# A change to a kernel

A Trainium2 kernel in raw Bass. Each change is traced through the code before it is run; then its result is given, and at the end why.

## The inputs

From the reference program:

~~~python
kernel_name = 'mk_sandwich_d1_jaxref_r8_4e29d8'
~~~

The reference program's inputs, by name, type and shape:

~~~text
L0_attn_x: float32 [16, 512, 128]
L0_attn_ln_w: float32 [4, 128]
L0_attn_ln_b: float32 [4, 128]
L0_attn_log_dt: float32 [4, 128]
L0_attn_A_re_log: float32 [4, 128, 32]
L0_attn_A_im: float32 [4, 128, 32]
L0_attn_C_re: float32 [4, 128, 32]
L0_attn_C_im: float32 [4, 128, 32]
L0_attn_D_skip: float32 [4, 128]
L0_attn_W_out: float32 [4, 256, 128]
L0_attn_b_out: float32 [4, 256]
L0_ffn_w1: float32 [8, 512, 128]
L0_ffn_w2: float32 [8, 128, 256]
L0_ffn_router_w: float32 [8, 128]
~~~

## The kernel

This version passes the check below. Parts that the changes do not touch are left out, as marked.

~~~python
import concourse.bass as bass
from concourse import mybir
from contextlib import ExitStack
P = 128
NL, H, N = 4, 128, 32
B, L = 16, 512
J = L // P
TILES = J * B
CHUNK = 16
CHUNKS = TILES // CHUNK
QUADS = TILES // 4
E, I = 8, 256
NA, NB = 16, 32
GROUP = 8
GROUPS = H // GROUP
SLOTS = 4
KPAD = 128
KROW = KPAD + L
EPS = 1e-5
F32 = mybir.dt.float32
ALU = mybir.AluOpType
ACT = mybir.ActivationFunctionType
AX = mybir.AxisListType
TWO_PI = 6.283185307179586
TWO_PI_HI = 6.28125
TWO_PI_LO = TWO_PI - TWO_PI_HI
ROUND = 12582912.0
PI = 3.1415925
class Steps:
    def __init__(self, eng, sem, base=0):
        self.eng, self.sem, self.base, self.n = eng, sem, base, 0
    def done(self, ins):
        ins.then_inc(self.sem, 1)
        self.n += 1
    def after(self):
        self.eng.wait_ge(self.sem, self.base + self.n)
def build(nc, x, a_re_log, a_im, c_re, c_im, log_dt, d_skip, ln_w, ln_b, w_out, b_out, w1, w2, router, out):
    kd = nc.dram_tensor("kernels_dram", [NL, H, KROW], F32)
    ctx = ExitStack()
    with ctx:
        def sb(name, shape):
            return ctx.enter_context(nc.sbuf_tensor(name, shape, F32))
        def sem(name):
            return ctx.enter_context(nc.semaphore(name))
        bank = [ctx.enter_context(nc.psum_tensor(f"bank{i}", [P, 512], F32)) for i in range(8)]
        hres = sb("hres", [P, TILES, H])
        zbuf = sb("zbuf", [P, TILES * H])
        ybuf = sb("ybuf", [P, TILES, H])
        toep = sb("toep", [P, SLOTS, GROUP, L])
        z_conv = zbuf[:, :].rearrange("p (h t) -> p h t", h=H)
        z_tok = zbuf[:, :].rearrange("p (t h) -> p t h", h=H)
        toep_flat = toep[:, :, :, :].rearrange("p s g l -> p (s g l)")
        ln_tmp = sb("ln_tmp", [P, CHUNK, H])
        stats = sb("stats", [P, CHUNK, 6])
        mean = sb("mean", [P, CHUNK])
# ... lines 56 to 58 left out
        rstd = sb("rstd", [P, CHUNK])
        neg_half = sb("neg_half", [P, CHUNK])
        lnw = sb("lnw", [P, NL + 1, H])
        lnb = sb("lnb", [P, NL + 1, H])
        ident = sb("ident", [P, P])
        wo = sb("wo", [P, NL, 2 * H])
        wo_cur = sb("wo_cur", [P, 2 * H])
        bo = sb("bo", [P, NL, 2])
        bo_half = sb("bo_half", [P, NL, 2])
        bo_cur = sb("bo_cur", [P, 2])
        glu_work = sb("glu_work", [P, 4, 2, 512])
        g_act = glu_work[:, 0].rearrange("p s (t n) -> p s t n", t=4)
        g_tanh, g_lin, g_out = glu_work[:, 1], glu_work[:, 2], glu_work[:, 3]
        half_pi = sb("half_pi", [P, 1])
        one_col = sb("one_col", [P, 1])
        par = sb("par", [P, 6, H])
        sm = sb("sm", [P, 16, H])
        d_row = glu_work[:].rearrange("p a b n -> p (a b n)").rearrange("p (h b) -> p h b", h=H)
        d_in = sb("d_in", [NL, H])
        d_sel = sb("d_sel", [P, NL, NA])
        iota = sb("iota", [P, NB + NA])
        def big(buf, at, n):
            return buf[:, at:at + H * n].rearrange("p (h n) -> p h n", h=H)
# ... lines 82 to 86 left out
        q_ang = big(ybuf_flat, 2 * H * NA, NB)
# ... lines 88 to 92 left out
        p_t1 = big(toep_flat, 4 * H * NA, NA)
        p_t2 = big(toep_flat, 5 * H * NA, NA)
        cp_blk = toep_flat[:, 4 * H * NA:6 * H * NA].rearrange("p (s k c l a) -> p s k c l a", s=2, k=2, c=16, l=NL)
        k_sb = q_ang[0:NL * NA]
        zeros = ln_tmp[:, 0:4, :]
        w1_sb = toep_flat[:, 10240:11264].rearrange("p (s n) -> p s n", s=2)
        w2_sb = toep_flat[:, 11264:11776].rearrange("p (s c n) -> p s c n", s=2, c=2)
        router_sb = sb("router_sb", [P, E])
        route = toep_flat[:, 0:12 * TILES * E].rearrange("p (k t e) -> p k t e", k=12, e=E)
        rank = sb("rank", [P, E])
        gate_act = toep_flat[:, 11776:12800].rearrange("p (c n) -> p c n", c=2)
        inner = toep_flat[:, 8192:8192 + 2048].rearrange("p (s c n) -> p s c n", s=2, c=2)
        s_x, s_par, s_wts, s_dskip = sem("x_loaded"), sem("par_loaded"), sem("weights_loaded"), sem("dskip_loaded")
        s_const, s_iota, s_sel = sem("const_ready"), sem("iota_ready"), sem("sel_ready")
        s_dve, s_ln_dve, s_lay_dve = sem("dve_steps"), sem("ln_steps"), sem("layer_dve_steps")
        s_act, s_wo, s_bo, s_bh = sem("act_steps"), sem("wo_ready"), sem("bo_ready"), sem("bo_halved")
# ... lines 109 to 112 left out
        s_cp, s_qready, s_dpad = sem("cp_ready"), sem("q_ready"), sem("dpad_ready")
        s_blk, s_kps, s_ksb = sem("blk_staged"), sem("kernel_psum"), sem("kernel_evacuated")
        s_blk0 = sem("blk_zeroed")
        s_kd, s_kz = sem("kernels_stored"), sem("pad_stored")
        s_var, s_rstd = sem("ln_var"), sem("ln_rstd")
        s_toep = [sem(f"toep_loaded{s}") for s in range(SLOTS)]
        s_z, s_conv, s_y = sem("z_ready"), sem("conv_done"), sem("y_ready")
        s_yT, s_gelu, s_w, s_glu_in = sem("yT_done"), sem("gelu_done"), sem("w_done"), sem("glu_in")
        s_glu, s_back, s_hadd = sem("glu_done"), sem("back_done"), sem("h_added")
# ... lines 122 to 129 left out
        def _(sp):
            sp.dma_start(par[:, 0, :], a_re_log).then_inc(s_par, 16)
            for layer in range(NL):
                sp.dma_start(par[layer * N:(layer + 1) * N, 1, :],
                             bass.AP(log_dt.tensor, layer * H, [[0, N], [1, H]])).then_inc(s_par, 16)
            sp.dma_start(par[:, 2, :], a_im).then_inc(s_par, 16)
            sp.dma_start(par[:, 3, :], c_re).then_inc(s_par, 16)
            sp.dma_start(par[:, 4, :], c_im).then_inc(s_par, 16)
            sp.dma_start(d_in[:, :], d_skip).then_inc(s_dskip, 16)
            sp.dma_start(hres[:, :, :], x).then_inc(s_x, 16)
            sp.dma_start(lnw[:, 0:NL, :], bass.AP(ln_w.tensor, 0, [[0, P], [H, NL], [1, H]])).then_inc(s_wts, 16)
            sp.dma_start(lnb[:, 0:NL, :], bass.AP(ln_b.tensor, 0, [[0, P], [H, NL], [1, H]])).then_inc(s_wts, 16)
            sp.dma_start(wo[:, :, :], w_out).then_inc(s_wts, 16)
            sp.dma_start(bo[:, :, :], b_out).then_inc(s_wts, 16)
            sp.dma_start(router_sb[:, :], router).then_inc(s_wts, 16)
            sp.wait_ge(s_const, 1)
            sp.dma_start(kd[:, :, 0:KPAD].rearrange("l h k -> h l k"), zeros).then_inc(s_kz, 16)
            sp.wait_ge(s_ksb, 2 + H // 16)
            for layer in range(NL):
                sp.dma_start(kd[layer, :, KPAD:KROW].rearrange("h (a b) -> a h b", b=NB),
                             k_sb[layer * NA:(layer + 1) * NA]).then_inc(s_kd, 16)
            sp.wait_ge(s_kd, 16 * NL)
            sp.wait_ge(s_kz, 16)
            with sp.Fori(0, NL) as layer:
                with sp.Fori(0, GROUPS // SLOTS) as g:
                    for s in range(SLOTS):
                        sp.wait_ge(s_conv, layer * GROUPS + g * SLOTS + s + 1)
                        first = KPAD - (P - 1)
                        src = bass.AP(kd, layer * (H * KROW) + g * (SLOTS * GROUP * KROW)
                                      + (s * GROUP * KROW + first), [[1, P], [KROW, GROUP], [1, L]])
                        sp.dma_start(toep[:, s, :, :], src).then_inc(s_toep[s], 16)
            sp.wait_ge(s_yT, NL * TILES // 4)
            sp.dma_start(ybuf[:, :, :], x).then_inc(s_x2, 16)
            for e in range(E):
                if e >= 2:
                    sp.wait_ge(s_yexp, (e - 1) * QUADS)
                sp.dma_start(w1_sb[:, e % 2, :], w1[e, :, :]).then_inc(s_w1[e % 2], 16)
                sp.dma_start(w2_sb[:, e % 2, :, :], w2[e, :, :, :]).then_inc(s_w1[e % 2], 16)
            for c in range(CHUNKS):
                sp.wait_ge(s_res, c + 1)
                sp.dma_start(out[:, c * CHUNK:(c + 1) * CHUNK, :], z_tok[:, c * CHUNK:(c + 1) * CHUNK, :]).then_inc(s_out, 16)
            sp.wait_ge(s_out, 16 * CHUNKS)
        @block.gpsimd
        def _(pool):
            nc.gpsimd.memset(ln_tmp[:, 0:4, :], 0.0).then_inc(s_const, 1)
            nc.gpsimd.iota(iota[:, 0:NB], pattern=[[1, NB]], base=0, channel_multiplier=0,
                           allow_small_or_imprecise_dtypes=True).then_inc(s_iota, 1)
            nc.gpsimd.iota(iota[:, NB:NB + NA], pattern=[[NB, NA]], base=0, channel_multiplier=0,
                           allow_small_or_imprecise_dtypes=True).then_inc(s_iota, 1)
            nc.gpsimd.iota(rank[:, :], pattern=[[-1, E]], base=E, channel_multiplier=0,
                           allow_small_or_imprecise_dtypes=True).then_inc(s_iota, 1)
            nc.gpsimd.memset(ident[:, :], 0.0).then_inc(s_sel, 1)
            nc.gpsimd.memset(d_sel[:, :, :], 0.0).then_inc(s_sel, 1)
            nc.gpsimd.memset(neg_half[:, :], -0.5).then_inc(s_sel, 1)
            nc.gpsimd.memset(half_pi[:, :], TWO_PI / 4).then_inc(s_iota, 1)
            nc.gpsimd.memset(lnw[:, NL, :], 1.0).then_inc(s_sel, 1)
            nc.gpsimd.memset(lnb[:, NL, :], 0.0).then_inc(s_sel, 1)
            pool.wait_ge(s_sel, 5)
            nc.gpsimd.affine_select(out=ident[:, :], in_=ident[:, :], compare_op=ALU.not_equal, fill=1.0,
                                    base=0, pattern=[[-1, P]], channel_multiplier=1).then_inc(s_sel, 1)
            nc.gpsimd.affine_select(out=d_sel[:, :, :], in_=d_sel[:, :, :], compare_op=ALU.not_equal, fill=1.0,
                                    base=0, pattern=[[-NA, NL], [-1, NA]], channel_multiplier=NA).then_inc(s_sel, 1)
            pool.wait_ge(s_small, 1)
            pool.wait_ge(s_iota, 2)
            nc.gpsimd.tensor_tensor(p_mag, sm[:, 1, :].unsqueeze(2).to_broadcast([P, H, NA]),
                                    iota[:, NB:NB + NA].unsqueeze(1).to_broadcast([P, H, NA]), ALU.mult).then_inc(s_pmag, 1)
            nc.gpsimd.tensor_tensor(q_re, sm[:, 1, :].unsqueeze(2).to_broadcast([P, H, NB]),
                                    iota[:, 0:NB].unsqueeze(1).to_broadcast([P, H, NB]), ALU.mult).then_inc(s_qmag_in, 1)
            pool.wait_ge(s_cp, 1)
            nc.gpsimd.memset(cp_blk, 0.0).then_inc(s_blk0, 1)
            with pool.Fori(0, 2 * CHUNKS + NL * CHUNKS + 2 * CHUNKS) as i:
                pool.wait_ge(s_var, i + 1)
                nc.gpsimd.tensor_tensor(rstd[:, :], var[:, :], neg_half[:, :], ALU.pow).then_inc(s_rstd, 1)
        @block.scalar
        def _(act):
            A = nc.scalar.activation
            act.wait_ge(s_par, 16 * (4 + NL))
# ... lines 207 to 242 left out
            act.wait_ge(s_wts, 16 * 5)
            A(bo_half[:, :, :], bo[:, :, :], ACT.Copy, scale=0.5).then_inc(s_bh, 1)
            act.wait_ge(s_bh, 1)
            act.sem_inc(s_y, 2)
            with act.Fori(0, NL) as layer:
                for g in range(GROUPS):
                    act.wait_ge(s_conv, SLOTS + layer * GROUPS + g + 1)
                    A(ybuf[:, :, g * GROUP:(g + 1) * GROUP],
                      bank[g % 2][:, :].rearrange("p (c t) -> p t c", c=GROUP), ACT.Copy).then_inc(s_y, 1)
                A(wo_cur[:, :], wo[:, bass.ds(layer, 1), :].rearrange("p a n -> p (a n)"), ACT.Copy).then_inc(s_wo, 1)
                A(bo_cur[:, :], bo_half[:, bass.ds(layer, 1), :].rearrange("p a n -> p (a n)"), ACT.Copy).then_inc(s_bo, 1)
                act.wait_ge(s_bo, layer + 1)
                def gelu(q):
                    act.wait_ge(s_yT, layer * QUADS + q + 1)
                    ap = bank[q % 2][:, :]
                    back = bass.AP(ap.tensor, ap.offset + P - 1, [list(ap.ap[0]), [P, 4], [-1, P]])
                    A(g_act[:, q % 2, :, :], back, ACT.Gelu_apprx_tanh).then_inc(s_gelu, 1)
                def halves(q):
                    act.wait_ge(s_w, layer * QUADS + q + 1)
                    act.wait_ge(s_glu, layer * QUADS + q + 1)
                    A(g_tanh[:, q % 2, :], bank[4 + q % 2][:, :], ACT.Tanh, scale=0.5,
                      bias=bo_cur[:, 1:2]).then_inc(s_glu_in, 1)
                    A(g_lin[:, q % 2, :], bank[2 + q % 2][:, :], ACT.Identity, scale=0.5,
                      bias=bo_cur[:, 0:1]).then_inc(s_glu_in, 1)
                for q in range(QUADS + 1):
                    if q < QUADS:
                        gelu(q)
                    if q > 0:
                        halves(q - 1)
            for q in range(QUADS):
                act.wait_ge(s_z2T, q + 1)
                A(zbuf[:, q * 512:(q + 1) * 512], bank[q % 2][:, :], ACT.Copy).then_inc(s_z2sb, 1)
            act.wait_ge(s_rexp_in, 1)
# ... lines 276 to 282 left out
        @block.tensor
        def _(pe):
            MM = nc.tensor.matmul
            pe.sem_inc(s_kps, 2)
            pe.wait_ge(s_dpad, 1)
            pe.wait_ge(s_sel, 7)
            pe.wait_ge(s_qready, 1)
            with pe.Fori(0, 4) as g2:
                for s in range(2):
# ... lines 292 to 304 left out
            with pe.Fori(0, NL) as layer:
                pe.wait_ge(s_z, (layer + 1) * CHUNKS)
                for g in range(GROUPS):
                    pe.wait_ge(s_toep[g % SLOTS], (layer * (GROUPS // SLOTS) + g // SLOTS + 1) * 16)
                    pe.wait_ge(s_y, layer * GROUPS + g + 1)
                    for c in range(GROUP):
                        for d in range(J):
                            last = MM(bank[g % 2][:, c * TILES + d * B:(c + 1) * TILES],
                                      toep[:, g % SLOTS, c, d * P:(d + 1) * P],
                                      z_conv[:, g * GROUP + c, 0:TILES - d * B], start=(d == 0), stop=(d == J - 1))
                    last.then_inc(s_conv, 1)
                pe.wait_ge(s_y, 2 + (layer + 1) * GROUPS)
                pe.wait_ge(s_wo, layer + 1)
                def forward(q):
                    for t in range(4):
                        last = nc.tensor.transpose(bank[q % 2][:, t * P:(t + 1) * P], ybuf[:, q * 4 + t, :], ident[:, :])
                    last.then_inc(s_yT, 1)
                def weights(q):
                    pe.wait_ge(s_gelu, layer * QUADS + q + 1)
                    g = g_act[:, q % 2, :, :].rearrange("p a t -> p (a t)")
                    MM(bank[2 + q % 2][:, :], wo_cur[:, 0:H], g, start=True, stop=True)
                    MM(bank[4 + q % 2][:, :], wo_cur[:, H:2 * H], g, start=True, stop=True).then_inc(s_w, 1)
                def backward(q):
                    pe.wait_ge(s_glu, 2 + layer * QUADS + q + 1)
                    pe.wait_ge(s_hadd, layer * QUADS + q + 1)
                    for t in range(4):
                        last = nc.tensor.transpose(bank[6 + q % 2][:, t * P:(t + 1) * P],
                                                   g_out[:, q % 2, t * P:(t + 1) * P], ident[:, :])
                    last.then_inc(s_back, 1)
# ... lines 334 to 360 left out
                        def up(k, c):
                            pe.wait_ge(s_inner, (at + k) * 2 + c + 1)
                            z = zbuf[:, bass.ds((qc * 4 + k) * 512, 512)]
                            MM(bank[2 * c][:, :], w1_sb[:, s, c * P:(c + 1) * P], z, start=True, stop=True)
                            MM(bank[2 * c + 1][:, :], w1_sb[:, s, I + c * P:I + (c + 1) * P], z,
                               start=True, stop=True).then_inc(s_up, 1)
# ... lines 367 to 382 left out
        def _(dve):
            V = nc.vector
            TT, STT, TS = V.tensor_tensor, V.scalar_tensor_tensor, V.tensor_scalar
# ... lines 386 to 391 left out
            def turns(ang, cnt, after_count=None):
                st.done(TS(cnt, ang, 1.0 / TWO_PI, ROUND, ALU.mult, ALU.add))
                st.after()
                st.done(TS(cnt, cnt, ROUND, None, ALU.subtract))
                st.after()
                st.done(STT(ang, cnt, -TWO_PI_HI, ang, ALU.mult, ALU.add))
                st.after()
                st.done(STT(ang, cnt, -TWO_PI_LO, ang, ALU.mult, ALU.add))
                st.after()
                if after_count is not None:
                    dve.sem_inc(after_count, 1)
                return TS(ang, ang, PI, -PI, ALU.min, ALU.max)
            def over(v, n):
                return v.unsqueeze(2).to_broadcast([P, H, n])
# ... lines 406 to 415 left out
            turns(sm[:, 4, :], sm[:, 10, :]).then_inc(s_pcyc, 1)
            turns(p_ang, p_cnt).then_inc(s_pcyc, 1)
            turns(q_ang, q_cnt, s_qcyc).then_inc(s_qcyc, 1)
            dve.wait_ge(s_dskip, 16)
            st.after()
            V.tensor_copy(d_row[0:NL, :, 0:1], d_in[:, :].unsqueeze(2)).then_inc(s_dpad, 1)
            t, sin_y, sin_h, cos_y, e_re, e_im = (sm[:, k, :] for k in (3, 5, 6, 8, 12, 13))
            aim = par[:, 2, :]
            dve.wait_ge(s_exp1, 3)
# ... lines 425 to 457 left out
            st.after()
            st.done(TT(sm[:, 11, :], sm[:, 11, :], sm[:, 12, :], ALU.subtract))
            st.done(TT(sm[:, 13, :], sm[:, 13, :], sm[:, 15, :], ALU.add))
            dve.wait_ge(s_pmag_done, 1)
            dve.wait_ge(s_ptrig, 2)
            st.done(TT(p_cnt, p_cnt, p_mag, ALU.mult))
            st.done(TT(p_sin, p_sin, p_mag, ALU.mult))
# ... lines 465 to 477 left out
            with dve.Fori(0, 4) as g2:
                for s in range(2):
                    dve.wait_ge(s_kps, 2 + g2 * 2 + s + 1)
                    V.tensor_copy(k_sb[:, bass.ds((g2 * 2 + s) * 16, 16), :],
                                  bank[s][0:NL * NA, :].rearrange("p (c b) -> p c b", b=NB)).then_inc(s_ksb, 1)
            def moments(sp, tiles, chunk_no):
                for k in range(CHUNK):
                    sp.done(V.bn_stats(stats[:, k, :], tiles(k)))
                sp.after()
                sp.done(TT(mean[:, :], stats[:, :, 1], stats[:, :, 4], ALU.add))
                sp.done(TT(diff[:, :], stats[:, :, 1], stats[:, :, 4], ALU.subtract))
                sp.done(TT(m2[:, :], stats[:, :, 2], stats[:, :, 5], ALU.add))
                sp.after()
                sp.done(TS(mean[:, :], mean[:, :], 0.5, None, ALU.mult))
                sp.done(STT(diff[:, :], diff[:, :], 0.25, diff[:, :], ALU.mult, ALU.mult))
                sp.done(TS(m2[:, :], m2[:, :], 1.0 / H, EPS, ALU.mult, ALU.add))
                sp.after()
                TT(var[:, :], m2[:, :], diff[:, :], ALU.add).then_inc(s_var, 1)
                dve.wait_ge(s_rstd, chunk_no + 1)
            def layer_norm_affine(sp, tiles, chunk, which, chunk_no, signal):
                moments(sp, tiles, chunk_no)
                w = lnw[:, which, :].rearrange("p a h -> p (a h)")
                b = lnb[:, which, :].rearrange("p a h -> p (a h)")
                for k in range(CHUNK):
                    sp.done(STT(ln_tmp[:, k, :], tiles(k), mean[:, k:k + 1], w, ALU.subtract, ALU.mult))
                sp.after()
                for k in range(CHUNK):
                    dst = z_conv[:, :, bass.ds(chunk * CHUNK + k, 1)].rearrange("p h a -> p (h a)")
                    last = STT(dst, ln_tmp[:, k, :], rstd[:, k:k + 1], b, ALU.mult, ALU.add)
                    if k < CHUNK - 1:
                        sp.done(last)
                last.then_inc(signal, 1)
            def row(buf, t):
                return buf[:, bass.ds(t, 1), :].rearrange("p a h -> p (a h)")
            dve.wait_ge(s_x, 16)
            dve.wait_ge(s_wts, 16 * 5)
            dve.wait_ge(s_sel, 7)
            dve.wait_ge(s_kps, 2 + 8)
            dve.wait_ge(s_kz, 16)
            START_STEPS = 2 * (16 + 6) + 16 + 31
            for c in range(CHUNKS):
                sp = Steps(dve, s_ln_dve, c * START_STEPS)
                tiles = lambda k: hres[:, c * CHUNK + k, :]
                moments(sp, tiles, c * 2)
                for k in range(CHUNK):
                    sp.done(TS(tiles(k), tiles(k), mean[:, k:k + 1], rstd[:, k:k + 1], ALU.subtract, ALU.mult))
                sp.after()
                layer_norm_affine(sp, tiles, c, slice(0, 1), c * 2 + 1, s_z)
                assert sp.n == START_STEPS, sp.n
            LAYER_STEPS = CHUNKS * (22 + 31)
            with dve.Fori(0, NL) as layer:
                sp = Steps(dve, s_lay_dve, layer * LAYER_STEPS)
                def glu(q):
                    dve.wait_ge(s_glu_in, (layer * QUADS + q + 1) * 2)
                    STT(g_out[:, q % 2, :], g_tanh[:, q % 2, :], 1.0, g_lin[:, q % 2, :],
                        ALU.add, ALU.mult).then_inc(s_glu, 1)
                def residual(q):
                    dve.wait_ge(s_back, layer * QUADS + q + 1)
                    h4 = hres[:, q * 4:(q + 1) * 4, :].rearrange("p t h -> p (t h)")
                    TT(h4, bank[6 + q % 2][:, :], h4, ALU.add).then_inc(s_hadd, 1)
                for q in range(QUADS + 1):
                    if q < QUADS:
                        glu(q)
                    if q > 0:
                        residual(q - 1)
                    if q > 0 and q % 4 == 0:
                        c = q // 4 - 1
                        dve.wait_ge(s_hadd, 2 + layer * QUADS + q)
                        layer_norm_affine(sp, lambda k: hres[:, c * CHUNK + k, :], c, bass.ds(layer + 1, 1),
                                          2 * CHUNKS + layer * CHUNKS + c, s_z)
                assert sp.n == LAYER_STEPS, sp.n
            dve.wait_ge(s_x2, 16)
            dve.wait_ge(s_z, (NL + 1) * CHUNKS)
            st.after()
            done = 2 * CHUNKS + NL * CHUNKS
            for c in range(CHUNKS):
                tiles = slice(c * CHUNK, (c + 1) * CHUNK)
                st.done(TT(hres[:, tiles, :], ybuf[:, tiles, :], z_conv[:, :, tiles].rearrange("p h t -> p t h"), ALU.add))
                st.after()
                moments(st, lambda k: hres[:, c * CHUNK + k, :], done + c)
                for k in range(CHUNK):
                    last = TS(ybuf[:, c * CHUNK + k, :], hres[:, c * CHUNK + k, :], mean[:, k:k + 1], rstd[:, k:k + 1],
                              ALU.subtract, ALU.mult)
                    if k < CHUNK - 1:
# ... lines 562 to 565 left out
            R = [route[:, k] for k in range(12)]
            one = [route[:, k, :, 0:1] for k in range(12)]
            def wide(v):
                return v.to_broadcast([P, TILES, E])
# ... lines 570 to 604 left out
                    def product(k, c):
                        dve.wait_ge(s_silu, (at + k) * 2 + c + 1)
                        TT(inner[:, k % 2, c, :], bank[2 * c + 1][:, :], gate_act[:, c, :], ALU.mult).then_inc(s_inner, 1)
# ... lines 608 to 625 left out
            for c in range(CHUNKS):
                tiles = slice(c * CHUNK, (c + 1) * CHUNK)
                moments(st, lambda k: ybuf[:, c * CHUNK + k, :], done + c)
                for k in range(CHUNK):
                    t = c * CHUNK + k
                    st.done(TS(ybuf[:, t, :], ybuf[:, t, :], mean[:, k:k + 1], rstd[:, k:k + 1], ALU.subtract, ALU.mult))
                st.after()
                TT(z_tok[:, tiles, :], ybuf[:, tiles, :], hres[:, tiles, :], ALU.add).then_inc(s_res, 1)
_NAMES = ("x", "a_re_log", "a_im", "c_re", "c_im", "log_dt", "d_skip", "ln_w", "ln_b", "w_out", "b_out",
          "w1", "w2", "router")
def kernel(**inputs):
# ... lines 637 to 649 left out
    for name, a in zip(_NAMES, laid):
        a = np.ascontiguousarray(a)
        arrays[f"in_{name}"] = a
        args.append(nc.dram_tensor(f"in_{name}", a.shape, mybir.dt.from_np(a.dtype), kind="ExternalInput").ap())
    args.append(nc.dram_tensor("out_0", (P, TILES, H), F32, kind="ExternalOutput").ap())
# ... lines 655 to 659 left out
~~~

## The check

Each version is built for the chip and then run in the instruction-level simulator with its race detector on. The run must end, and the outputs must be finite and agree with the reference within bounds. A version can fail by a data race, a semaphore race, a deadlock, NaN or inf, wrong values, a read of memory that it has not written, or a refusal by the build. The simulator fills memory that was never written with NaN and refuses most reads of bytes that still belong to an earlier tile.

## Change 1, to the kernel above

~~~diff
--- before.py
+++ after.py
@@ -18,12 +18,16 @@
 KROW = KPAD + L
 EPS = 1e-5
 F32 = mybir.dt.float32
+F16 = mybir.dt.float16
+U32 = mybir.dt.uint32
 ALU = mybir.AluOpType
 ACT = mybir.ActivationFunctionType
 AX = mybir.AxisListType
 TWO_PI = 6.283185307179586
 TWO_PI_HI = 6.28125
 TWO_PI_LO = TWO_PI - TWO_PI_HI
+Z_SCALE = 1024.0
+K_SCALE = 8192.0
 ROUND = 12582912.0
 PI = 3.1415925
 class Steps:
@@ -35,7 +39,7 @@
     def after(self):
         self.eng.wait_ge(self.sem, self.base + self.n)
 def build(nc, x, a_re_log, a_im, c_re, c_im, log_dt, d_skip, ln_w, ln_b, w_out, b_out, w1, w2, router, out):
-    kd = nc.dram_tensor("kernels_dram", [NL, H, KROW], F32)
+    kd = nc.dram_tensor("kernels_dram", [NL, H, KROW, 2], F16)
     ctx = ExitStack()
     with ctx:
         def sb(name, shape):
@@ -47,7 +51,8 @@
         zbuf = sb("zbuf", [P, TILES * H])
         ybuf = sb("ybuf", [P, TILES, H])
         toep = sb("toep", [P, SLOTS, GROUP, L])
-        z_conv = zbuf[:, :].rearrange("p (h t) -> p h t", h=H)
+        toep16 = toep[:, :, :, :].bitcast(F16).rearrange("p s g (l k) -> p s g l k", k=2)
+        z_conv = zbuf[:, :].bitcast(F16).rearrange("p (h k t) -> p h k t", h=H, k=2)
         z_tok = zbuf[:, :].rearrange("p (t h) -> p t h", h=H)
         toep_flat = toep[:, :, :, :].rearrange("p s g l -> p (s g l)")
         ln_tmp = sb("ln_tmp", [P, CHUNK, H])
@@ -66,15 +71,19 @@
         bo = sb("bo", [P, NL, 2])
         bo_half = sb("bo_half", [P, NL, 2])
         bo_cur = sb("bo_cur", [P, 2])
+        lnw_cur = sb("lnw_cur", [P, 1, H])
+        same_layer = ln_tmp[:, 12, :]
+        unscale = sb("unscale", [P, NL])
+        unscale_cur = sb("unscale_cur", [P, 1])
+        shift = sb("shift", [P, CHUNK])
         glu_work = sb("glu_work", [P, 4, 2, 512])
         g_act = glu_work[:, 0].rearrange("p s (t n) -> p s t n", t=4)
         g_tanh, g_lin, g_out = glu_work[:, 1], glu_work[:, 2], glu_work[:, 3]
         half_pi = sb("half_pi", [P, 1])
         one_col = sb("one_col", [P, 1])
-        par = sb("par", [P, 6, H])
+        par = ln_tmp[:, 4:12, :]
         sm = sb("sm", [P, 16, H])
         d_row = glu_work[:].rearrange("p a b n -> p (a b n)").rearrange("p (h b) -> p h b", h=H)
-        d_in = sb("d_in", [NL, H])
         d_sel = sb("d_sel", [P, NL, NA])
         iota = sb("iota", [P, NB + NA])
         def big(buf, at, n):
@@ -93,7 +102,7 @@
         p_t1 = big(toep_flat, 4 * H * NA, NA)
         p_t2 = big(toep_flat, 5 * H * NA, NA)
         cp_blk = toep_flat[:, 4 * H * NA:6 * H * NA].rearrange("p (s k c l a) -> p s k c l a", s=2, k=2, c=16, l=NL)
-        k_sb = q_ang[0:NL * NA]
+        k_sb = q_ang[0:NL * NA].bitcast(F16).rearrange("p h (b k) -> p h b k", k=2)
         zeros = ln_tmp[:, 0:4, :]
         w1_sb = toep_flat[:, 10240:11264].rearrange("p (s n) -> p s n", s=2)
         w2_sb = toep_flat[:, 11264:11776].rearrange("p (s c n) -> p s c n", s=2, c=2)
@@ -102,7 +111,7 @@
         rank = sb("rank", [P, E])
         gate_act = toep_flat[:, 11776:12800].rearrange("p (c n) -> p c n", c=2)
         inner = toep_flat[:, 8192:8192 + 2048].rearrange("p (s c n) -> p s c n", s=2, c=2)
-        s_x, s_par, s_wts, s_dskip = sem("x_loaded"), sem("par_loaded"), sem("weights_loaded"), sem("dskip_loaded")
+        s_x, s_par, s_wts, s_dskip, s_scale = sem("x_loaded"), sem("par_loaded"), sem("weights_loaded"), sem("dskip_loaded"), sem("scale_rows_loaded")
         s_const, s_iota, s_sel = sem("const_ready"), sem("iota_ready"), sem("sel_ready")
         s_dve, s_ln_dve, s_lay_dve = sem("dve_steps"), sem("ln_steps"), sem("layer_dve_steps")
         s_act, s_wo, s_bo, s_bh = sem("act_steps"), sem("wo_ready"), sem("bo_ready"), sem("bo_halved")
@@ -113,6 +122,13 @@
         s_cp, s_qready, s_dpad = sem("cp_ready"), sem("q_ready"), sem("dpad_ready")
         s_blk, s_kps, s_ksb = sem("blk_staged"), sem("kernel_psum"), sem("kernel_evacuated")
         s_blk0 = sem("blk_zeroed")
+        s_same0, s_same, s_bound_in, s_bound, s_pw, s_pwT, s_unscale = (
+            sem("same_layer_zeroed"), sem("same_layer_ready"), sem("bound_terms"), sem("bound_psum"),
+            sem("unscale_rows"), sem("unscale_psum"), sem("unscale_ready"))
+        s_norm_in, s_norm, s_wmul, s_zf, s_z1 = (sem("norm_in"), sem("normalized"), sem("weighted"),
+                                                 sem("z_float"), sem("z_high"))
+        s_lnw_cur = sem("lnw_cur_ready")
+        s_lnw, s_k1 = sem("ln_weights_scaled"), sem("kernel_high")
         s_kd, s_kz = sem("kernels_stored"), sem("pad_stored")
         s_var, s_rstd = sem("ln_var"), sem("ln_rstd")
         s_toep = [sem(f"toep_loaded{s}") for s in range(SLOTS)]
@@ -132,10 +148,13 @@
             for layer in range(NL):
                 sp.dma_start(par[layer * N:(layer + 1) * N, 1, :],
                              bass.AP(log_dt.tensor, layer * H, [[0, N], [1, H]])).then_inc(s_par, 16)
+            for k, row_of in ((5, ln_w), (6, ln_b), (7, d_skip)):
+                for layer in range(NL):
+                    sp.dma_start(par[layer * N:(layer + 1) * N, k, :],
+                                 bass.AP(row_of.tensor, layer * H, [[0, N], [1, H]])).then_inc(s_scale, 16)
             sp.dma_start(par[:, 2, :], a_im).then_inc(s_par, 16)
             sp.dma_start(par[:, 3, :], c_re).then_inc(s_par, 16)
             sp.dma_start(par[:, 4, :], c_im).then_inc(s_par, 16)
-            sp.dma_start(d_in[:, :], d_skip).then_inc(s_dskip, 16)
             sp.dma_start(hres[:, :, :], x).then_inc(s_x, 16)
             sp.dma_start(lnw[:, 0:NL, :], bass.AP(ln_w.tensor, 0, [[0, P], [H, NL], [1, H]])).then_inc(s_wts, 16)
             sp.dma_start(lnb[:, 0:NL, :], bass.AP(ln_b.tensor, 0, [[0, P], [H, NL], [1, H]])).then_inc(s_wts, 16)
@@ -143,11 +162,12 @@
             sp.dma_start(bo[:, :, :], b_out).then_inc(s_wts, 16)
             sp.dma_start(router_sb[:, :], router).then_inc(s_wts, 16)
             sp.wait_ge(s_const, 1)
-            sp.dma_start(kd[:, :, 0:KPAD].rearrange("l h k -> h l k"), zeros).then_inc(s_kz, 16)
+            sp.dma_start(kd[:, :, 0:KPAD, :].rearrange("l h k i -> h l (k i)"),
+                         zeros.bitcast(F16)).then_inc(s_kz, 16)
             sp.wait_ge(s_ksb, 2 + H // 16)
             for layer in range(NL):
-                sp.dma_start(kd[layer, :, KPAD:KROW].rearrange("h (a b) -> a h b", b=NB),
-                             k_sb[layer * NA:(layer + 1) * NA]).then_inc(s_kd, 16)
+                sp.dma_start(kd[layer, :, KPAD:KROW, :].rearrange("h (a b) k -> a h (b k)", b=NB),
+                             k_sb[layer * NA:(layer + 1) * NA].rearrange("p h b k -> p h (b k)")).then_inc(s_kd, 16)
             sp.wait_ge(s_kd, 16 * NL)
             sp.wait_ge(s_kz, 16)
             with sp.Fori(0, NL) as layer:
@@ -155,9 +175,9 @@
                     for s in range(SLOTS):
                         sp.wait_ge(s_conv, layer * GROUPS + g * SLOTS + s + 1)
                         first = KPAD - (P - 1)
-                        src = bass.AP(kd, layer * (H * KROW) + g * (SLOTS * GROUP * KROW)
-                                      + (s * GROUP * KROW + first), [[1, P], [KROW, GROUP], [1, L]])
-                        sp.dma_start(toep[:, s, :, :], src).then_inc(s_toep[s], 16)
+                        src = bass.AP(kd, layer * (H * KROW * 2) + g * (SLOTS * GROUP * KROW * 2)
+                                      + (s * GROUP * KROW + first) * 2, [[2, P], [KROW * 2, GROUP], [1, 2 * L]])
+                        sp.dma_start(toep16[:, s].rearrange("p g l k -> p g (l k)"), src).then_inc(s_toep[s], 16)
             sp.wait_ge(s_yT, NL * TILES // 4)
             sp.dma_start(ybuf[:, :, :], x).then_inc(s_x2, 16)
             for e in range(E):
@@ -182,13 +202,19 @@
             nc.gpsimd.memset(d_sel[:, :, :], 0.0).then_inc(s_sel, 1)
             nc.gpsimd.memset(neg_half[:, :], -0.5).then_inc(s_sel, 1)
             nc.gpsimd.memset(half_pi[:, :], TWO_PI / 4).then_inc(s_iota, 1)
-            nc.gpsimd.memset(lnw[:, NL, :], 1.0).then_inc(s_sel, 1)
+            nc.gpsimd.memset(lnw[:, NL, :], Z_SCALE).then_inc(s_sel, 1)
+            nc.gpsimd.memset(same_layer, 0.0).then_inc(s_same0, 1)
+            pool.wait_ge(s_same0, 1)
+            for layer in range(NL):
+                rows = slice(layer * N, (layer + 1) * N)
+                nc.gpsimd.memset(same_layer[rows, rows], 1.0).then_inc(s_same, 1)
+            pool.wait_ge(s_same, NL)
             nc.gpsimd.memset(lnb[:, NL, :], 0.0).then_inc(s_sel, 1)
             pool.wait_ge(s_sel, 5)
             nc.gpsimd.affine_select(out=ident[:, :], in_=ident[:, :], compare_op=ALU.not_equal, fill=1.0,
                                     base=0, pattern=[[-1, P]], channel_multiplier=1).then_inc(s_sel, 1)
-            nc.gpsimd.affine_select(out=d_sel[:, :, :], in_=d_sel[:, :, :], compare_op=ALU.not_equal, fill=1.0,
-                                    base=0, pattern=[[-NA, NL], [-1, NA]], channel_multiplier=NA).then_inc(s_sel, 1)
+            nc.gpsimd.affine_select(out=d_sel[:, :, 0:1], in_=d_sel[:, :, 0:1], compare_op=ALU.not_equal, fill=1.0,
+                                    base=0, pattern=[[-N, NL], [0, 1]], channel_multiplier=1).then_inc(s_sel, 1)
             pool.wait_ge(s_small, 1)
             pool.wait_ge(s_iota, 2)
             nc.gpsimd.tensor_tensor(p_mag, sm[:, 1, :].unsqueeze(2).to_broadcast([P, H, NA]),
@@ -197,9 +223,27 @@
                                     iota[:, 0:NB].unsqueeze(1).to_broadcast([P, H, NB]), ALU.mult).then_inc(s_qmag_in, 1)
             pool.wait_ge(s_cp, 1)
             nc.gpsimd.memset(cp_blk, 0.0).then_inc(s_blk0, 1)
-            with pool.Fori(0, 2 * CHUNKS + NL * CHUNKS + 2 * CHUNKS) as i:
+            def root(i):
                 pool.wait_ge(s_var, i + 1)
                 nc.gpsimd.tensor_tensor(rstd[:, :], var[:, :], neg_half[:, :], ALU.pow).then_inc(s_rstd, 1)
+            def weigh(i, w):
+                pool.wait_ge(s_norm, (i + 1) * CHUNK)
+                nc.gpsimd.tensor_tensor(ln_tmp[:, :, :], ln_tmp[:, :, :],
+                                        w.to_broadcast([P, CHUNK, H]), ALU.mult).then_inc(s_wmul, 1)
+            for c in range(CHUNKS):
+                root(2 * c)
+                root(2 * c + 1)
+                if c == 0:
+                    pool.wait_ge(s_lnw, 2)
+                weigh(c, lnw[:, 0:1, :])
+            with pool.Fori(0, NL) as layer:
+                for c in range(CHUNKS):
+                    root(2 * CHUNKS + layer * CHUNKS + c)
+                    if c == 0:
+                        pool.wait_ge(s_lnw_cur, layer + 1)
+                    weigh(CHUNKS + layer * CHUNKS + c, lnw_cur[:, :, :])
+            for c in range(2 * CHUNKS):
+                root(2 * CHUNKS + NL * CHUNKS + c)
         @block.scalar
         def _(act):
             A = nc.scalar.activation
@@ -243,20 +287,33 @@
             act.wait_ge(s_wts, 16 * 5)
             A(bo_half[:, :, :], bo[:, :, :], ACT.Copy, scale=0.5).then_inc(s_bh, 1)
             act.wait_ge(s_bh, 1)
-            act.sem_inc(s_y, 2)
+            act.wait_ge(s_pwT, 1)
+            act.wait_ge(s_lnw, 2)
+            A(unscale[:, :], bank[3][:, 0:P:N], ACT.Copy).then_inc(s_unscale, 1)
+            act.wait_ge(s_unscale, 1)
+            def normalize(i, tiles):
+                act.wait_ge(s_norm_in, i + 1)
+                for k in range(CHUNK):
+                    A(ln_tmp[:, k, :], tiles(k), ACT.Identity, scale=rstd[:, k:k + 1],
+                      bias=shift[:, k:k + 1]).then_inc(s_norm, 1)
+            def high_part(i, c):
+                act.wait_ge(s_zf, i + 1)
+                A(z_conv[:, :, 0, c * CHUNK:(c + 1) * CHUNK].rearrange("p h t -> p t h"), ln_tmp[:, :, :],
+                  ACT.Copy).then_inc(s_z1, 1)
+            for c in range(CHUNKS):
+                normalize(c, lambda k: hres[:, c * CHUNK + k, :])
+                high_part(c, c)
             with act.Fori(0, NL) as layer:
-                for g in range(GROUPS):
-                    act.wait_ge(s_conv, SLOTS + layer * GROUPS + g + 1)
-                    A(ybuf[:, :, g * GROUP:(g + 1) * GROUP],
-                      bank[g % 2][:, :].rearrange("p (c t) -> p t c", c=GROUP), ACT.Copy).then_inc(s_y, 1)
                 A(wo_cur[:, :], wo[:, bass.ds(layer, 1), :].rearrange("p a n -> p (a n)"), ACT.Copy).then_inc(s_wo, 1)
                 A(bo_cur[:, :], bo_half[:, bass.ds(layer, 1), :].rearrange("p a n -> p (a n)"), ACT.Copy).then_inc(s_bo, 1)
-                act.wait_ge(s_bo, layer + 1)
+                A(unscale_cur[:, :], unscale[:, bass.ds(layer, 1)], ACT.Copy).then_inc(s_bo, 1)
+                A(lnw_cur[:, :, :], lnw[:, bass.ds(layer + 1, 1), :], ACT.Copy).then_inc(s_lnw_cur, 1)
+                act.wait_ge(s_bo, (layer + 1) * 2)
                 def gelu(q):
                     act.wait_ge(s_yT, layer * QUADS + q + 1)
                     ap = bank[q % 2][:, :]
                     back = bass.AP(ap.tensor, ap.offset + P - 1, [list(ap.ap[0]), [P, 4], [-1, P]])
-                    A(g_act[:, q % 2, :, :], back, ACT.Gelu_apprx_tanh).then_inc(s_gelu, 1)
+                    A(g_act[:, q % 2, :, :], back, ACT.Gelu_apprx_tanh, scale=unscale_cur[:, 0:1]).then_inc(s_gelu, 1)
                 def halves(q):
                     act.wait_ge(s_w, layer * QUADS + q + 1)
                     act.wait_ge(s_glu, layer * QUADS + q + 1)
@@ -264,11 +321,16 @@
                       bias=bo_cur[:, 1:2]).then_inc(s_glu_in, 1)
                     A(g_lin[:, q % 2, :], bank[2 + q % 2][:, :], ACT.Identity, scale=0.5,
                       bias=bo_cur[:, 0:1]).then_inc(s_glu_in, 1)
-                for q in range(QUADS + 1):
+                for q in range(QUADS + 4):
                     if q < QUADS:
                         gelu(q)
-                    if q > 0:
+                    if 0 < q <= QUADS:
                         halves(q - 1)
+                    c = q // 4 - 1
+                    if c >= 0 and q % 4 == 1:
+                        normalize(CHUNKS + layer * CHUNKS + c, lambda k: hres[:, c * CHUNK + k, :])
+                    if c >= 0 and q % 4 == 3:
+                        high_part(CHUNKS + layer * CHUNKS + c, c)
             for q in range(QUADS):
                 act.wait_ge(s_z2T, q + 1)
                 A(zbuf[:, q * 512:(q + 1) * 512], bank[q % 2][:, :], ACT.Copy).then_inc(s_z2sb, 1)
@@ -283,9 +345,14 @@
         @block.tensor
         def _(pe):
             MM = nc.tensor.matmul
+            pe.wait_ge(s_same, NL)
+            pe.wait_ge(s_bound_in, 1)
+            MM(bank[2][:, 0:H], same_layer, sm[:, 0, :], start=True, stop=True).then_inc(s_bound, 1)
+            pe.wait_ge(s_pw, 1)
+            nc.tensor.transpose(bank[3][:, 0:P], sm[:, 0, :], ident[:, :]).then_inc(s_pwT, 1)
+            pe.wait_ge(s_sel, 7)
             pe.sem_inc(s_kps, 2)
             pe.wait_ge(s_dpad, 1)
-            pe.wait_ge(s_sel, 7)
             pe.wait_ge(s_qready, 1)
             with pe.Fori(0, 4) as g2:
                 for s in range(2):
@@ -308,10 +375,12 @@
                     pe.wait_ge(s_toep[g % SLOTS], (layer * (GROUPS // SLOTS) + g // SLOTS + 1) * 16)
                     pe.wait_ge(s_y, layer * GROUPS + g + 1)
                     for c in range(GROUP):
+                        dst = bank[(g % 2) * 2 + c // 4][:, :].rearrange("p (c k t) -> p c k t", c=4, k=2)[:, c % 4]
                         for d in range(J):
-                            last = MM(bank[g % 2][:, c * TILES + d * B:(c + 1) * TILES],
-                                      toep[:, g % SLOTS, c, d * P:(d + 1) * P],
-                                      z_conv[:, g * GROUP + c, 0:TILES - d * B], start=(d == 0), stop=(d == J - 1))
+                            for k in range(2):
+                                last = MM(dst[:, :, d * B:], toep16[:, g % SLOTS, c, d * P:(d + 1) * P, k],
+                                          z_conv[:, g * GROUP + c, :, 0:TILES - d * B],
+                                          start=(d == 0 and k == 0), stop=(d == J - 1 and k == 1))
                     last.then_inc(s_conv, 1)
                 pe.wait_ge(s_y, 2 + (layer + 1) * GROUPS)
                 pe.wait_ge(s_wo, layer + 1)
@@ -416,9 +485,6 @@
             turns(sm[:, 4, :], sm[:, 10, :]).then_inc(s_pcyc, 1)
             turns(p_ang, p_cnt).then_inc(s_pcyc, 1)
             turns(q_ang, q_cnt, s_qcyc).then_inc(s_qcyc, 1)
-            dve.wait_ge(s_dskip, 16)
-            st.after()
-            V.tensor_copy(d_row[0:NL, :, 0:1], d_in[:, :].unsqueeze(2)).then_inc(s_dpad, 1)
             t, sin_y, sin_h, cos_y, e_re, e_im = (sm[:, k, :] for k in (3, 5, 6, 8, 12, 13))
             aim = par[:, 2, :]
             dve.wait_ge(s_exp1, 3)
@@ -458,6 +524,58 @@
             st.after()
             st.done(TT(sm[:, 11, :], sm[:, 11, :], sm[:, 12, :], ALU.subtract))
             st.done(TT(sm[:, 13, :], sm[:, 13, :], sm[:, 15, :], ALU.add))
+            st.after()
+            def magnitude(out, a):
+                return TS(out.bitcast(U32), a.bitcast(U32), 0x7FFFFFFF, None, ALU.bitwise_and)
+            def power(out, a):
+                return TS(out.bitcast(U32), a.bitcast(U32), 0x7F800000, None, ALU.bitwise_and)
+            dve.wait_ge(s_scale, 16 * 3 * NL)
+            st.done(magnitude(sm[:, 14, :], sm[:, 11, :]))
+            st.done(magnitude(sm[:, 15, :], sm[:, 13, :]))
+            for k in (5, 6):
+                st.done(magnitude(par[:, k, :], par[:, k, :]))
+            st.done(magnitude(sm[:, 10, :], par[:, 7, :]))
+            st.after()
+            TT(sm[:, 0, :], sm[:, 14, :], sm[:, 15, :], ALU.add).then_inc(s_bound_in, 1)
+            st.done(STT(par[:, 5, :], par[:, 5, :], 12.0, par[:, 6, :], ALU.mult, ALU.add))
+            st.after()
+            st.done(TS(par[:, 5, :], par[:, 5, :], 1e-30, None, ALU.max))
+            st.after()
+            st.done(power(par[:, 5, :], par[:, 5, :]))
+            dve.wait_ge(s_bound, 1)
+            st.done(TT(sm[:, 10, :], bank[2][:, 0:H], sm[:, 10, :], ALU.add))
+            st.after()
+            st.done(TS(sm[:, 10, :], sm[:, 10, :], 1e-30, None, ALU.max))
+            st.after()
+            st.done(power(sm[:, 10, :], sm[:, 10, :]))
+            st.after()
+            STT(sm[:, 0, :], sm[:, 10, :], 1.0 / (K_SCALE * Z_SCALE), par[:, 5, :], ALU.mult, ALU.mult).then_inc(s_pw, 1)
+            st.done(V.reciprocal(sm[:, 14, :], sm[:, 10, :]))
+            st.after()
+            st.done(STT(sm[:, 11, :], sm[:, 14, :], K_SCALE, sm[:, 11, :], ALU.mult, ALU.mult))
+            st.done(STT(sm[:, 13, :], sm[:, 14, :], K_SCALE, sm[:, 13, :], ALU.mult, ALU.mult))
+            STT(d_row[:, :, 0:1], sm[:, 14, :].unsqueeze(2), K_SCALE, par[:, 7, :].unsqueeze(2),
+                ALU.mult, ALU.mult).then_inc(s_dpad, 1)
+            st.after()
+            dve.wait_ge(s_wts, 16 * 5)
+            work = [ln_tmp[:, 13 + k, :] for k in range(2)]
+            for layer in range(NL):
+                st.done(magnitude(work[0], lnw[:, layer, :]))
+                st.done(magnitude(work[1], lnb[:, layer, :]))
+                st.after()
+                st.done(STT(work[0], work[0], 12.0, work[1], ALU.mult, ALU.add))
+                st.after()
+                st.done(TS(work[0], work[0], 1e-30, None, ALU.max))
+                st.after()
+                st.done(power(work[0], work[0]))
+                st.after()
+                st.done(V.reciprocal(work[0], work[0]))
+                st.after()
+                last = STT(lnw[:, layer, :], lnw[:, layer, :], Z_SCALE, work[0], ALU.mult, ALU.mult)
+                st.done(last)
+                st.done(STT(lnb[:, layer, :], lnb[:, layer, :], Z_SCALE, work[0], ALU.mult, ALU.mult))
+                st.after()
+            dve.sem_inc(s_lnw, 2)
             dve.wait_ge(s_pmag_done, 1)
             dve.wait_ge(s_ptrig, 2)
             st.done(TT(p_cnt, p_cnt, p_mag, ALU.mult))
@@ -478,11 +596,15 @@
             with dve.Fori(0, 4) as g2:
                 for s in range(2):
                     dve.wait_ge(s_kps, 2 + g2 * 2 + s + 1)
-                    V.tensor_copy(k_sb[:, bass.ds((g2 * 2 + s) * 16, 16), :],
-                                  bank[s][0:NL * NA, :].rearrange("p (c b) -> p c b", b=NB)).then_inc(s_ksb, 1)
+                    k_ps = bank[s][0:NL * NA, :].rearrange("p (c b) -> p c b", b=NB)
+                    part = [k_sb[:, bass.ds((g2 * 2 + s) * 16, 16), :, k] for k in range(2)]
+                    V.tensor_copy(part[0], k_ps).then_inc(s_k1, 1)
+                    dve.wait_ge(s_k1, g2 * 2 + s + 1)
+                    TT(part[1], k_ps, part[0], ALU.subtract).then_inc(s_ksb, 1)
             def moments(sp, tiles, chunk_no):
-                for k in range(CHUNK):
-                    sp.done(V.bn_stats(stats[:, k, :], tiles(k)))
+                if tiles is not None:
+                    for k in range(CHUNK):
+                        sp.done(V.bn_stats(stats[:, k, :], tiles(k)))
                 sp.after()
                 sp.done(TT(mean[:, :], stats[:, :, 1], stats[:, :, 4], ALU.add))
                 sp.done(TT(diff[:, :], stats[:, :, 1], stats[:, :, 4], ALU.subtract))
@@ -493,20 +615,17 @@
                 sp.done(TS(m2[:, :], m2[:, :], 1.0 / H, EPS, ALU.mult, ALU.add))
                 sp.after()
                 TT(var[:, :], m2[:, :], diff[:, :], ALU.add).then_inc(s_var, 1)
+            def prepare(sp, i, chunk_no):
                 dve.wait_ge(s_rstd, chunk_no + 1)
-            def layer_norm_affine(sp, tiles, chunk, which, chunk_no, signal):
-                moments(sp, tiles, chunk_no)
-                w = lnw[:, which, :].rearrange("p a h -> p (a h)")
-                b = lnb[:, which, :].rearrange("p a h -> p (a h)")
-                for k in range(CHUNK):
-                    sp.done(STT(ln_tmp[:, k, :], tiles(k), mean[:, k:k + 1], w, ALU.subtract, ALU.mult))
-                sp.after()
-                for k in range(CHUNK):
-                    dst = z_conv[:, :, bass.ds(chunk * CHUNK + k, 1)].rearrange("p h a -> p (h a)")
-                    last = STT(dst, ln_tmp[:, k, :], rstd[:, k:k + 1], b, ALU.mult, ALU.add)
-                    if k < CHUNK - 1:
-                        sp.done(last)
-                last.then_inc(signal, 1)
+                STT(shift[:, :], mean[:, :], -1.0, rstd[:, :], ALU.mult, ALU.mult).then_inc(s_norm_in, 1)
+            def bias(i, which):
+                dve.wait_ge(s_wmul, i + 1)
+                TT(ln_tmp[:, :, :], ln_tmp[:, :, :], lnb[:, which, :].to_broadcast([P, CHUNK, H]),
+                   ALU.add).then_inc(s_zf, 1)
+            def low_part(i, c):
+                dve.wait_ge(s_z1, i + 1)
+                hi, lo = (z_conv[:, :, k, c * CHUNK:(c + 1) * CHUNK].rearrange("p h t -> p t h") for k in range(2))
+                TT(lo, ln_tmp[:, :, :], hi, ALU.subtract).then_inc(s_z, 1)
             def row(buf, t):
                 return buf[:, bass.ds(t, 1), :].rearrange("p a h -> p (a h)")
             dve.wait_ge(s_x, 16)
@@ -514,19 +633,28 @@
             dve.wait_ge(s_sel, 7)
             dve.wait_ge(s_kps, 2 + 8)
             dve.wait_ge(s_kz, 16)
-            START_STEPS = 2 * (16 + 6) + 16 + 31
             for c in range(CHUNKS):
-                sp = Steps(dve, s_ln_dve, c * START_STEPS)
                 tiles = lambda k: hres[:, c * CHUNK + k, :]
-                moments(sp, tiles, c * 2)
+                moments(st, tiles, c * 2)
+                dve.wait_ge(s_rstd, 2 * c + 1)
                 for k in range(CHUNK):
-                    sp.done(TS(tiles(k), tiles(k), mean[:, k:k + 1], rstd[:, k:k + 1], ALU.subtract, ALU.mult))
-                sp.after()
-                layer_norm_affine(sp, tiles, c, slice(0, 1), c * 2 + 1, s_z)
-                assert sp.n == START_STEPS, sp.n
-            LAYER_STEPS = CHUNKS * (22 + 31)
+                    st.done(TS(tiles(k), tiles(k), mean[:, k:k + 1], rstd[:, k:k + 1], ALU.subtract, ALU.mult))
+                st.after()
+                moments(st, tiles, c * 2 + 1)
+                prepare(st, c, c * 2 + 1)
+                bias(c, slice(0, 1))
+                low_part(c, c)
+            LAYER_STEPS = CHUNKS * 22
+            dve.sem_inc(s_y, 2)
             with dve.Fori(0, NL) as layer:
                 sp = Steps(dve, s_lay_dve, layer * LAYER_STEPS)
+                for g in range(GROUPS):
+                    dve.wait_ge(s_conv, SLOTS + layer * GROUPS + g + 1)
+                    for half in range(2):
+                        src = bank[(g % 2) * 2 + half][:, :].rearrange("p (c k t) -> p c t k", c=4, k=2)
+                        dst = ybuf[:, :, g * GROUP + half * 4:g * GROUP + half * 4 + 4].rearrange("p t c -> p c t")
+                        last = V.tensor_reduce(dst, src, AX.X, ALU.add)
+                    last.then_inc(s_y, 1)
                 def glu(q):
                     dve.wait_ge(s_glu_in, (layer * QUADS + q + 1) * 2)
                     STT(g_out[:, q % 2, :], g_tanh[:, q % 2, :], 1.0, g_lin[:, q % 2, :],
@@ -535,16 +663,24 @@
                     dve.wait_ge(s_back, layer * QUADS + q + 1)
                     h4 = hres[:, q * 4:(q + 1) * 4, :].rearrange("p t h -> p (t h)")
                     TT(h4, bank[6 + q % 2][:, :], h4, ALU.add).then_inc(s_hadd, 1)
-                for q in range(QUADS + 1):
+                    dve.wait_ge(s_hadd, 2 + layer * QUADS + q + 1)
+                    for k in range(4):
+                        sp.done(V.bn_stats(stats[:, (q % 4) * 4 + k, :], hres[:, q * 4 + k, :]))
+                for q in range(QUADS + 5):
+                    c = q // 4 - 1
+                    norm_no = CHUNKS + layer * CHUNKS + c
                     if q < QUADS:
                         glu(q)
-                    if q > 0:
+                    if c >= 0 and q % 4 == 1 and c < CHUNKS:
+                        prepare(sp, norm_no, 2 * CHUNKS + layer * CHUNKS + c)
+                    if c >= 0 and q % 4 == 3:
+                        bias(norm_no, bass.ds(layer + 1, 1))
+                    if c >= 1 and q % 4 == 0:
+                        low_part(norm_no - 1, c - 1)
+                    if 0 < q <= QUADS:
                         residual(q - 1)
-                    if q > 0 and q % 4 == 0:
-                        c = q // 4 - 1
-                        dve.wait_ge(s_hadd, 2 + layer * QUADS + q)
-                        layer_norm_affine(sp, lambda k: hres[:, c * CHUNK + k, :], c, bass.ds(layer + 1, 1),
-                                          2 * CHUNKS + layer * CHUNKS + c, s_z)
+                        if q % 4 == 0:
+                            moments(sp, None, None)
                 assert sp.n == LAYER_STEPS, sp.n
             dve.wait_ge(s_x2, 16)
             dve.wait_ge(s_z, (NL + 1) * CHUNKS)
@@ -552,9 +688,14 @@
             done = 2 * CHUNKS + NL * CHUNKS
             for c in range(CHUNKS):
                 tiles = slice(c * CHUNK, (c + 1) * CHUNK)
-                st.done(TT(hres[:, tiles, :], ybuf[:, tiles, :], z_conv[:, :, tiles].rearrange("p h t -> p t h"), ALU.add))
+                hi, lo = (z_conv[:, :, k, tiles].rearrange("p h t -> p t h") for k in range(2))
+                st.done(TT(ln_tmp[:, :, :], hi, lo, ALU.add))
+                st.after()
+                st.done(STT(hres[:, tiles, :].rearrange("p t h -> p (t h)"), ln_tmp[:, :, :].rearrange("p t h -> p (t h)"),
+                            1.0 / Z_SCALE, ybuf[:, tiles, :].rearrange("p t h -> p (t h)"), ALU.mult, ALU.add))
                 st.after()
                 moments(st, lambda k: hres[:, c * CHUNK + k, :], done + c)
+                dve.wait_ge(s_rstd, done + c + 1)
                 for k in range(CHUNK):
                     last = TS(ybuf[:, c * CHUNK + k, :], hres[:, c * CHUNK + k, :], mean[:, k:k + 1], rstd[:, k:k + 1],
                               ALU.subtract, ALU.mult)
@@ -626,6 +767,7 @@
             for c in range(CHUNKS):
                 tiles = slice(c * CHUNK, (c + 1) * CHUNK)
                 moments(st, lambda k: ybuf[:, c * CHUNK + k, :], done + c)
+                dve.wait_ge(s_rstd, done + c + 1)
                 for k in range(CHUNK):
                     t = c * CHUNK + k
                     st.done(TS(ybuf[:, t, :], ybuf[:, t, :], mean[:, k:k + 1], rstd[:, k:k + 1], ALU.subtract, ALU.mult))
~~~

### Trace

1. The hunks, in order.
- Constants F16, U32, Z_SCALE, K_SCALE. `kd` becomes fp16 pairs; `toep16`, `z_conv` and `k_sb` become fp16 views with a hi/lo index.
- New tiles `lnw_cur`, `unscale`, `unscale_cur`, `shift`. `par` moves onto `ln_tmp[:, 4:12]`, `same_layer` onto `ln_tmp[:, 12]`; `d_in` goes.
- New semaphores for the bound, normalize, weigh, bias, high and low steps.
- SP: 12 row DMAs on `s_scale`; kernel and Toeplitz DMAs move fp16 pairs.
- GpSimd: `same_layer` memsets, new `d_sel` pattern, `root`/`weigh` sequence.
- ScalarE: `unscale`, `normalize`, `high_part`; quad loop `range(QUADS + 4)`; conv evacuation leaves.
- TensorE: bound matmul (bank 2), transpose (bank 3), conv over banks 0-3; `s_sel` wait moved.
- VectorE: bound and scaling block, hi/lo kernel split, `prepare`/`bias`/`low_part`, `tensor_reduce` evacuation, quad loop `range(QUADS + 5)`, final combine.

2. Shapes. TILES = 4*16 = 64. `zbuf` has 8192 fp32 per partition = 16384 fp16 = 128*2*64. A bank has 512 = 4*2*64 columns, so `dst[:, :, d * B:]` stays inside one bank, and GROUP = 8 channels fill two banks. The pair DMA moves 2*L = 1024 fp16 per channel, which is the 512 fp32 row of `toep`. Sizes agree. SBUF shrinks, since `par` (3072 bytes) and `d_in` (512) leave while `lnw_cur` (512) and a few small tiles arrive.

3. Accumulation. Does a later channel's `start` spoil an earlier one in the same bank? The start matmul (d=0, k=0) covers both z parts and all 64 columns, and a channel is finished before the next starts. The Trainium skill's PSUM page says `first_mm` clears bits, not data, so finished channels keep their sums.

4. Conv evacuation. `dve.sem_inc(s_y, 2)`, then group g waits `s_y >= layer*16+g+1`, so group g-2 has been evacuated before its banks (g%2)*2 and +1 are rewritten. At the next layer TensorE waits `s_z >= (layer+1)*4`, which follows the forward transposes, `gelu`, weights matmuls and halves that used banks 0-3. No conflict there.

5. The bound block. `TT(sm[:, 0, :], ...).then_inc(s_bound_in, 1)` feeds the matmul; VectorE waits `s_bound` before reading bank 2 and before rewriting sm[:, 0] and sm[:, 14]. `s_pw` feeds the transpose and ScalarE waits `s_pwT`. Magnitudes: z is below 2*1024, and the last row has scale 1024 with a normalized value under 12, so about 12000; fp16 holds both. Unscale is kernel power times z power over the two constants, per channel and layer, which matches the partition after `forward`.

6. Who writes `ident` before the new transpose? The affine_select is covered by `pe.wait_ge(s_sel, 7)`, and that wait now stands after the transpose. The waits in front are `s_same >= 4`, signalled before the affine_select is issued, `s_bound_in` and `s_pw`. An indirect order may run through `s_pmag`, ScalarE and the sines that VectorE reads, but those lines are left out. This stays a possible data race, not a certain one.

7. `d_sel` now selects partition N*layer and `d_row` is written on all partitions. The consuming matmul is left out, so nothing is concluded.

8. Prologue normalization, chunk 0. VectorE moments 0, GpSimd root 0, rescale, moments 1, root 1, `prepare` (s_norm_in = 1), ScalarE normalize (s_norm = 16), GpSimd weigh (s_wmul = 1), VectorE bias (s_zf = 1), ScalarE high (s_z1 = 1), VectorE low (s_z = 1). Each engine has these in that order. Chunk 1's prepare is behind low_part of chunk 0, so `ln_tmp` is free. The GpSimd wait on `s_lnw` is met by `dve.sem_inc(s_lnw, 2)` earlier. After four chunks s_norm_in = s_zf = s_z1 = s_z = 4.

9. Layer 0 on ScalarE, early quads. For each q: `gelu(q)`, `halves(q-1)`. After the halves in trip 4, quads 0-3 are done and s_glu_in = 8. Trip 5: gelu(5), then halves(4), so s_glu_in = 10. Then c = 5//4-1 = 0 and q%4 == 1, so `normalize(4, ...)` runs, beginning with `act.wait_ge(s_norm_in, 5)`. halves(5) belongs to trip 6 and is behind this wait.

10. Layer 0 on VectorE, the same trips. Trip 4: glu(4) waits `s_glu_in >= 10`, met by halves(4); residual(3), then moments for chunk 0, which signals s_var; GpSimd can do its root. Trip 5: the loop body starts with
`if q < QUADS: glu(q)`
and glu(5) executes `dve.wait_ge(s_glu_in, (layer * QUADS + q + 1) * 2)` = 12. Only after it comes `if c >= 0 and q % 4 == 1 and c < CHUNKS: prepare(...)`, which would raise s_norm_in from 4 to 5.

11. Can anything else break this? `s_glu_in` reaches 12 only through the two increments of halves(5), on ScalarE behind the s_norm_in wait. `s_norm_in` reaches 5 only through prepare, on VectorE behind the s_glu_in wait. Is there an initial credit on `s_glu_in`, as there is on `s_glu` and `s_hadd`? The consumers show those credits as a `2 +` in their waits (`s_glu, 2 + ...` in backward). The `s_glu_in` wait has no such offset, and glu reads the very g_tanh and g_lin that halves writes; a credit would let the passing kernel read them early. So the count starts at 0. ScalarE and VectorE wait on each other on every schedule.

12. The same skew recurs at quad 7: ScalarE's high_part in trip 7 waits for bias, which VectorE has behind glu(7), which needs halves(7) from trip 8. So the cycle is structural: halves lag one trip and the hand-offs use equal trip numbers. TensorE's queue cannot help, since its backward waits also depend on glu.

13. Remaining places. low_part falls at q = 8, 12, 16, 20 and prepare at 5, 9, 13, 17, so `ln_tmp` reuse would be ordered if the loop ran. LAYER_STEPS = 4*22 matches 64 bn_stats plus four times 6. The final combine multiplies hi+lo by 1/Z_SCALE, consistent with the 1024 row.

14. Weighing. The cycle at layer 0, quad 5 (s_norm_in stuck at 4 with 5 wanted, s_glu_in stuck at 10 with 12 wanted) is certain from printed lines. The `ident` read is earlier but only possible, as left-out waits may order it. The forecast is a deadlock.

Verdict before the run: it deadlocks (chance of passing: 3 in 100).

### Result

The version deadlocked.

~~~text
DeadlockException: Deadlock detected!
simulate(): machine quiescent with 19 timeline(s) still parked — deadlock:
  core 0 I-254: parked on SemWait { wait: SyncWait { sync_type: semaphore, id: 142, ant_name: Some("normalized"), wait_mode: sem_ge_reg, wait_value: None, wait_reg: Some("Pool_tmp_251") }, receive_overhead_ns: 35 }
  core 0 I-2603: parked on SemWait { wait: SyncWait { sync_type: semaphore, id: 164, ant_name: Some("glu_done"), wait_mode: sem_ge_reg, wait_value: None, wait_reg: Some("PE_tmp_1897") }, receive_overhead_ns: 12 }
  core 0 I-3919: parked on SemWait { wait: SyncWait { sync_type: semaphore, id: 163, ant_name: Some("glu_in"), wait_mode: sem_ge_reg, wait_value: None, wait_reg: Some("DVE_tmp_3916") }, receive_overhead_ns: 7 }
  core 0 I-4955: parked on SemWait { wait: SyncWait { sync_type: semaphore, id: 158, ant_name: Some("conv_done"), wait_mode: sem_ge_reg, wait_value: None, wait_reg: Some("SP_tmp_103") }, receive_overhead_ns: 0 }
  core 0 I-575: parked on SemWait { wait: SyncWait { sync_type: semaphore, id: 141, ant_name: Some("norm_in"), wait_mode: sem_ge_reg, wait_value: None, wait_reg: Some("Activation_tmp_572") }, receive_overhead_ns: 8 }
[cut]
~~~

## Trying a fix

Steps 9 to 12 found this. I-575 (ScalarE, `norm_in`) and I-3919 (VectorE, `glu_in`) are the two ends of that cycle; I-2603, I-254 and I-4955 likely wait downstream. The list is cut. VectorE must issue `prepare`, `bias` and `low_part` before its trip's `glu(q)`.

~~~diff
--- before.py
+++ after.py
@@ -670,6 +670,4 @@
                     c = q // 4 - 1
                     norm_no = CHUNKS + layer * CHUNKS + c
-                    if q < QUADS:
-                        glu(q)
                     if c >= 0 and q % 4 == 1 and c < CHUNKS:
                         prepare(sp, norm_no, 2 * CHUNKS + layer * CHUNKS + c)
@@ -678,4 +676,6 @@
                     if c >= 1 and q % 4 == 0:
                         low_part(norm_no - 1, c - 1)
+                    if q < QUADS:
+                        glu(q)
                     if 0 < q <= QUADS:
                         residual(q - 1)
~~~

In trip 5 `prepare` now needs only work through `glu(4)` and `residual(3)`, served by `halves(4)` before `normalize`. In trip 7 `bias` follows `glu(6)`, served by `halves(6)` before `high_part`; `low_part` in trip 8 needs only that `high_part`. Counts and LAYER_STEPS stay the same. The left-out TensorE quad order, the early `ident` read, and races or accuracy that the deadlock hid remain risks, but the order looks sound. Chance of passing: 82 in 100.

The patched version passed the check.

The run confirms that the new VectorE order ends without a deadlock or a reported race and with values within bounds; it was not run on a chip. This cures the fault and keeps every hand-off. `glu(q)` now stands behind the waits of `prepare`, `bias` or `low_part` in their trips. The "must" above holds for `prepare` and `bias` only if the ScalarE order stays, and it does not hold for `low_part`: in trip 8 `low_part` needs the `high_part` of ScalarE's trip 7, and `glu(8)` needs `halves(8)`, which stands before `normalize` in trip 9, so either order of those two ends. Moving `normalize` and `high_part` to later ScalarE trips is another place. That the other waits lay downstream rested partly on left-out lines.

## Why change 1 failed

Each engine executes its waits in program order, and here each increment stood behind its own engine's wait for the other engine. Before the change ScalarE took no part in the normalization, so its loop had no wait on VectorE's `prepare` or `bias`. A chip would hang too; the Trainium skill's page on debugging hangs lists unsatisfiable semaphore waits as a cause.

The trace in hindsight. Steps 9 to 11 decided it. Step 12's second cycle recounts correctly: `high_part` in trip 7 needs `bias`, which follows `glu(7)`, which needs `halves(7)` from trip 8. The failing run stopped before it, and the patch removes it with the same reordering. Step 11 inferred the zero start of `glu_in`; DVE parked on that semaphore agrees with it. Step 6, the early `ident` transpose, rested on left-out lines. The patched version has the same order there and drew no report on it, which says nothing certain about the chip. Step 7 stayed open at the left-out matmul; the patched version keeps that `d_sel` pattern.

To carry over. When a change inserts cross-engine hand-offs into software-pipelined loops, write both engines' program order for the first trip that has a hand-off, and follow every awaited increment back through the waits that stand ahead of it on its engine. An increment may stand behind a wait as long as that chain does not lead back to the engine's wait it is meant to release. Where a stage lags one trip on one engine, equal trip numbers can close such a cycle. The order inside the trip decides, as the patch shows with the trip numbers unchanged.
